# A change to a kernel

A Trainium2 kernel in raw Bass. Each change is traced through the code before it is run; then its result is given, and at the end why.

## The inputs

From the reference program:

~~~python
kernel_name = 'mk_sandwich_d2_jaxref_r8_d471f6'
~~~

The reference program's inputs, by name, type and shape:

~~~text
L0_attn_x: float32 [2, 1024, 128]
L0_attn_Wq: float32 [128, 128]
L0_attn_Wk: float32 [128, 128]
L0_attn_Wv: float32 [128, 128]
L0_attn_Wproj: float32 [128, 128]
L0_attn_bproj: float32 [128]
L0_attn_Wpre: float32 [128, 128]
L0_attn_bpre: float32 [128]
L0_attn_pi: float32 [1]
L0_ffn_router_weight: float32 [8, 128]
L0_ffn_ff_pre_act_weight: float32 [8, 512, 128]
L0_ffn_gate_weight: float32 [8, 512, 128]
L0_ffn_ff_post_act_weight: float32 [8, 128, 512]
L1_attn_Wq: float32 [128, 128]
L1_attn_Wk: float32 [32, 128]
L1_attn_Wv: float32 [32, 128]
L1_attn_Wo: float32 [128, 128]
L1_attn_E: float32 [255, 8]
L1_ffn_fc1_A: float32 [32, 128, 64]
L1_ffn_fc1_B: float32 [32, 64, 512]
L1_ffn_fc2_A: float32 [32, 512, 64]
L1_ffn_fc2_B: float32 [32, 64, 128]
L1_ffn_fc1_logits: float32 [32]
L1_ffn_fc2_logits: float32 [32]
~~~

## The kernel

This version passes the check below. Parts that the changes do not touch are left out, as marked.

~~~python
from contextlib import ExitStack, contextmanager
import concourse.bass as bass
from concourse import mybir
from concourse.alu_op_type import AluOpType as ALU
P = 128
B, N, C = 2, 1024, 128
TOK = B * N
NT = TOK // P
QT_N = N // P
H, DH = 16, 8
SPLIT = 3
KR = SPLIT * SPLIT * DH
E, DFF, TOPK = 8, 512, 2
CAP = -(-5 * TOK * TOPK // (4 * E))
FT = DFF // P
CH = 512
NCH = TOK // CH
TC = CH // P
EPS_LN = 1e-5
EPS_MOE = 1.1920929e-07
BAND = 512
# ... lines 22 to 25 left out
F32 = mybir.dt.float32
# ... lines 27 to 29 left out
SCORE_SCALE = DH ** -0.5
class Chain:
    def __init__(self, eng, sem):
        self.eng, self.sem, self.n = eng, sem, 0
    def __call__(self, ins):
        self.n += 1
        ins.then_inc(self.sem, 1)
        self.eng.wait_ge(self.sem, self.n)
class Phase:
    def __init__(self, nc, tag):
        self.nc, self.tag, self.ctx, self.sems = nc, tag, ExitStack(), []
    def sb(self, name, shape, dt=F32):
        return self.ctx.enter_context(self.nc.sbuf_tensor(f"{self.tag}_{name}", shape, dt))
    def pb(self, name, shape, dt=F32):
        return self.ctx.enter_context(self.nc.psum_tensor(f"{self.tag}_{name}", shape, dt))
    def sem(self, name):
        s = self.nc.alloc_semaphore(f"{self.tag}_{name}")
        self.sems.append(s)
        return s
@contextmanager
def phase(nc, tag):
    ph = Phase(nc, tag)
# ... lines 52 to 55 left out
def spread(ap, shape):
    return ap.to_broadcast(shape)
def layer_norm(nc, tag, src, dst=None, add_to=None):
    with phase(nc, tag) as ph:
        xc, sq = ph.sb("xc", [P, NT, C]), ph.sb("sq", [P, NT, C])
        mean, var, rstd = (ph.sb(n, [P, NT]) for n in ("mean", "var", "rstd"))
        s_var, s_std, s_own = ph.sem("var"), ph.sem("std"), ph.sem("own")
        full = [P, NT, C]
        with nc.Block() as block:
            @block.vector
            def _(dve):
                own = Chain(dve, s_own)
                own(nc.vector.reduce_sum(mean[:], src[:], AX))
                own(nc.vector.tensor_scalar(mean[:], mean[:], 1.0 / C, None, ALU.mult))
                own(nc.vector.tensor_tensor(xc[:], src[:], spread(mean[:].unsqueeze(2), full), ALU.subtract))
                own(nc.vector.tensor_tensor(sq[:], xc[:], xc[:], ALU.mult))
                own(nc.vector.reduce_sum(var[:], sq[:], AX))
                nc.vector.tensor_scalar(var[:], var[:], 1.0 / C, EPS_LN, ALU.mult, ALU.add).then_inc(s_var, 1)
                dve.wait_ge(s_std, 1)
                own(nc.vector.reciprocal(rstd[:], var[:]))
                scale = spread(rstd[:].unsqueeze(2), full)
                if add_to is None:
                    own(nc.vector.tensor_tensor(dst[:], xc[:], scale, ALU.mult))
                else:
                    own(nc.vector.tensor_tensor(sq[:], xc[:], scale, ALU.mult))
                    own(nc.vector.tensor_tensor(add_to[:], add_to[:], sq[:], ALU.add))
# ... lines 82 to 85 left out
def split(nc, own, f, parts):
    for i in range(SPLIT):
        own(nc.vector.tensor_copy(parts[:, i], f))
        if i < SPLIT - 1:
            own(nc.vector.tensor_tensor(f, f, parts[:, i], ALU.subtract))
def project(nc, tag, b, xn, w, gkv, QT, KT, V, idf, idb, pre=None, efar=None):
    nvar = 3 if efar is not None else 1
    wide, kw = H * DH, gkv * DH
    nf, nk, width = wide + nvar * kw, nvar * gkv, wide + 2 * kw
    with phase(nc, tag) as ph:
# ... lines 96 to 98 left out
        Qx = ph.sb("Qx", [P, 2, H, SPLIT, SPLIT, DH], BF16)
        Kx = ph.sb("Kx", [P, 2, nk, SPLIT, SPLIT, DH], BF16)
        psT = ph.pb("psT", [P, 2, 512])
        psQ = ph.pb("psQ", [P, 2, 512])
        psX = ph.pb("psX", [P, 4, 8, P], BF16)
        (s_t, s_xT, s_qkv, s_pm, s_pre, s_v, s_f, s_split, s_qx, s_kx, s_xq, s_xk, s_eq, s_ek, s_own) = (
            ph.sem(n) for n in "t xT qkv pm pre v f split qx kx xq xk eq ek own".split())
        with nc.Block() as block:
            @block.tensor
            def _(pe):
                def rows(n):
# ... lines 110 to 112 left out
                    nc.tensor.transpose(psT[:, s, 0:P], xn[:, b * QT_N + n, :], idf[:]).then_inc(s_t, 1)
# ... lines 114 to 117 left out
                    if pre:
                        nc.tensor.matmul(psT[:, s, P:2 * P], pre[0][:], xT[:, s, :], start=True, stop=True).then_inc(s_pm, 1)
                def across(n):
# ... lines 121 to 124 left out
                    for h in range(H):
# ... lines 126 to 139 left out
            def _(act):
                for n in range(QT_N + 1):
                    s = n % 2
                    if n < QT_N:
                        act.wait_ge(s_t, n + 1)
                        nc.scalar.activation(xT[:, s, :], psT[:, s, 0:P], ACT.Copy).then_inc(s_xT, 1)
                        act.wait_ge(s_f, n + 1)
                        nc.scalar.activation(V[:, n, :, 0:DH], psQ[:, s, wide + kw:width].rearrange("p (g d) -> p g d", d=DH),
                                             ACT.Copy).then_inc(s_v, 1)
                        if pre:
                            act.wait_ge(s_pm, n + 1)
                            nc.scalar.activation(pre[2][:, n * P:(n + 1) * P], psT[:, s, P:2 * P], ACT.Silu,
                                                 bias=pre[1][:, 0:1]).then_inc(s_pre, 1)
                    if n:
                        act.wait_ge(s_xq, n)
                        nc.scalar.activation(QT[0:KR, :, (n - 1) * P:n * P], psX[0:KR, 0:2].rearrange("p a h t -> p (a h) t"),
                                             ACT.Copy).then_inc(s_eq, 1)
            @block.vector
            def _(dve):
                own = Chain(dve, s_own)
                for n in range(QT_N + 1):
                    s = n % 2
                    if n < QT_N:
                        dve.wait_ge(s_qkv, n + 1)
                        own(nc.vector.tensor_scalar(f[:, s, 0:wide], psQ[:, s, 0:wide], -SCORE_SCALE, None, ALU.mult))
                        if efar is not None:
                            for j in range(2):
                                own(nc.vector.tensor_tensor(f[:, s, wide + (j + 1) * kw:wide + (j + 2) * kw],
                                                            psQ[:, s, wide:wide + kw], efar[:, j, :], ALU.add))
                        nc.vector.tensor_copy(f[:, s, wide:wide + kw], psQ[:, s, wide:wide + kw]).then_inc(s_f, 1)
                        dve.wait_ge(s_f, n + 1)
                        if n >= 2:
                            dve.wait_ge(s_kx, n - 1)
                        split(nc, own, f[:, s, :], parts[:, s])
# ... lines 174 to 176 left out
                        for i in range(SPLIT):
                            last = nc.vector.tensor_copy(
                                Qx[:, s, :, i], spread(parts[:, s, i, 0:wide].rearrange("p (h d) -> p h d", d=DH).unsqueeze(2),
                                                       [P, H, SPLIT, DH]))
                        last.then_inc(s_qx, 1)
                    if n:
                        dve.wait_ge(s_xk, n)
                        nc.vector.tensor_copy(
                            KT[0:KR, :, (n - 1) * P:n * P],
                            psX[0:KR, 2:4].rearrange("p a h t -> p (a h) t")[:, 0:nk, :]).then_inc(s_ek, 1)
            @block.gpsimd
            def _(pool):
                for n in range(QT_N):
# ... lines 190 to 193 left out
                    for j in range(SPLIT):
                        last = nc.gpsimd.tensor_copy(
                            Kx[:, s, :, :, j], spread(parts[:, s, j, wide:nf].rearrange("p (g d) -> p g d", d=DH).unsqueeze(2),
                                                      [P, nk, SPLIT, DH]))
                    last.then_inc(s_kx, 1)
def shared_logits(nc, tag, preT, negpi, L):
    with phase(nc, tag) as ph:
        ps = ph.pb("ps", [P, 2, N])
        s_mm, s_even, s_odd = ph.sem("mm"), ph.sem("even"), ph.sem("odd")
        with nc.Block() as block:
            @block.tensor
            def _(pe):
                for t in range(QT_N):
                    if t >= 2:
                        pe.wait_ge(s_odd if t % 2 else s_even, t // 2)
                    for c in range(N // 512):
                        last = nc.tensor.matmul(ps[:, t % 2, c * 512:(c + 1) * 512], preT[:, t * P:(t + 1) * P],
                                                preT[:, c * 512:(c + 1) * 512], start=True, stop=True)
                    last.then_inc(s_mm, 1)
            @block.scalar
            def _(act):
                for t in range(0, QT_N, 2):
                    act.wait_ge(s_mm, t + 1)
                    nc.scalar.activation(L[:, t, :], ps[:, 0, :], ACT.Copy, scale=negpi[:, 0:1]).then_inc(s_even, 1)
            @block.vector
            def _(dve):
# ... lines 220 to 239 stand in the diff
            psE = ph.pb("psE", [P, BAND])
            s_e, s_rows = ph.sem("e"), ph.sem("rows")
            s_wr = [ph.sem(f"wr{i}") for i in range(4)]
            s_bias = [ph.sem(f"bias{i}") for i in range(QT_N)]
        with nc.Block() as block:
            @block.tensor
            def _(pe):
                def scores(h, qt, u):
                    if not (type(u) is int and u == 0):
                        pe.wait_ge(s_z, u)
                    for var, k0, k1 in segments(qt):
                        kh = h if gkv == H else var * gkv + h // RPT
                        last = nc.tensor.matmul(psS[:, k0:k1], QT[0:KR, h, qt * P:(qt + 1) * P], KT[0:KR, kh, k0:k1],
                                                start=True, stop=True)
                    last.then_inc(s_s, 1)
                def relative(h, qt, v):
# ... lines 256 to 277 stand in the diff
                            scores(h + 1, qt + 2 - QT_N, u + 2)
# ... lines 279 to 287 stand in the diff
                scores(0, 0, 0)
                scores(0, 1, 1)
                head(0, first=True)
# ... lines 291 to 308 stand in the diff
                        dve.wait_ge(s_s, u + 1)
                        nc.vector.memset(touch[:, 0, qt:qt + 1], 0.0)
                        if rel:
                            dve.wait_ge(s_bias[qt], h * 16 + 16)
# ... lines 313 to 335 stand in the diff
                def gather(v, slot, reuse):
                    if reuse is not None:
                        act.wait_ge(s_wr[slot], reuse)
                    act.wait_ge(s_e, v + 1)
                    nc.scalar.activation(rows[:, slot, :], psE[:], ACT.Copy).then_inc(s_rows, 1)
# ... lines 341 to 348 stand in the diff
                    for qt in range(QT_N):
                        gather(qt, qt % 4, 16 if qt >= 4 else None)
                with act.Fori(0, H - 1) as h:
                    head(h)
                head(H - 1, final=True)
            if rel:
                @block.sync
                def _(sp):
                    def store(h, qt):
                        sp.wait_ge(s_rows, h * QT_N + (qt + 1))
                        sp.dma_start(scratch[qt], rows[:, qt % 4, :]).then_inc(s_wr[qt % 4], 16)
                    def fetch(h, qt):
                        sp.wait_ge(s_wr[qt % 4], h * 32 + (16 if qt < 4 else 32))
                        lo, hi = max(qt - 1, 0), min(qt + 2, QT_N)
                        src = scratch[qt]
                        skew = bass.AP(src.tensor, src.offset + 255 - P * (qt - lo), [[BAND - 1, P], [1, (hi - lo) * P]])
                        sp.dma_start(A[:, qt, lo * P:hi * P], skew).then_inc(s_bias[qt], 16)
                    def head(h, first=False):
                        for qt in range(QT_N):
                            store(h, qt)
                            if qt >= 2:
                                fetch(h, qt - 2)
                            elif not first:
                                fetch(h - 1, qt - 2 + QT_N)
                    head(0, first=True)
                    with sp.Fori(1, H) as h:
                        head(h)
                    for qt in (QT_N - 2, QT_N - 1):
                        fetch(H - 1, qt)
                    for qt in range(QT_N):
                        sp.wait_ge(s_bias[qt], 16 * H)
def output_projection(nc, tag, attn, w, y, idf, residual=None, bias=None):
    with phase(nc, tag) as ph:
        aT = ph.sb("aT", [P, 2, CH])
        psT = ph.pb("psT", [P, 2, CH])
        psY = ph.pb("psY", [P, 2, TC, C])
        s_t, s_aT, s_y, s_out, s_own = (ph.sem(n) for n in "t aT y out own".split())
        with nc.Block() as block:
            @block.tensor
            def _(pe):
                for g in range(NCH + 1):
                    if g < NCH:
                        for t in range(TC):
                            last = nc.tensor.transpose(psT[:, g % 2, t * P:(t + 1) * P], attn[:, g * TC + t, :], idf[:])
                        last.then_inc(s_t, 1)
# ... lines 394 to 402 left out
            def _(act):
                for g in range(NCH):
                    act.wait_ge(s_t, g + 1)
                    if g >= 2:
                        act.wait_ge(s_y, g - 1)
                    nc.scalar.activation(aT[:, g % 2, :], psT[:, g % 2, :], ACT.Copy).then_inc(s_aT, 1)
            @block.vector
            def _(dve):
                own = Chain(dve, s_own)
                if bias is not None:
                    own(nc.vector.tensor_tensor(residual[:], residual[:], spread(bias[:].unsqueeze(1), [P, NT, C]), ALU.add))
                for g in range(NCH):
# ... lines 415 to 418 left out
                    else:
                        nc.vector.tensor_tensor(out, psY[:, g % 2], residual[:, g * TC:(g + 1) * TC, :], ALU.add).then_inc(s_out, 1)
def to_columns(nc, tag, xn, hT, idf, router=None, logits=None):
    with phase(nc, tag) as ph:
        psT = ph.pb("psT", [P, 2, CH])
        psL = ph.pb("psL", [P, NT, E])
        s_t, s_h, s_l, s_done = (ph.sem(n) for n in "t h l done".split())
        with nc.Block() as block:
            @block.tensor
            def _(pe):
                for g in range(NCH):
                    if g >= 2:
                        pe.wait_ge(s_h, g - 1)
                    for t in range(TC):
                        last = nc.tensor.transpose(psT[:, g % 2, t * P:(t + 1) * P], xn[:, g * TC + t, :], idf[:])
                    last.then_inc(s_t, 1)
# ... lines 435 to 440 left out
            def _(act):
                for g in range(NCH):
                    act.wait_ge(s_t, g + 1)
                    nc.scalar.activation(hT[:, g * CH:(g + 1) * CH], psT[:, g % 2, :], ACT.Copy).then_inc(s_h, 1)
# ... lines 445 to 449 left out
def route(nc, tag, logits, kw, con):
    full = [P, NT, E]
    flat = "p t e -> p (t e)"
    with phase(nc, tag) as ph:
        p, pick, cand, w, sel, key = (ph.sb(n, full) for n in "p pick cand w sel key".split())
        r = ph.sb("r", [P, NT])
        r2 = ph.sb("r2", [P, NT])
        wide = ph.sb("wide", [P, NT, E, HI])
        col = ph.sb("col", [P, TOK])
        junk = ph.sb("junk", [P, TOK])
        ok, thr, cnt, hot, lo, unit, step, tmp = (ph.sb(n, [P, 1]) for n in "ok thr cnt hot lo unit step tmp".split())
        thrw = ph.sb("thrw", [P, P])
        thrt = ph.sb("thrt", [P, E])
        gt, eq = ph.sb("gt", full), ph.sb("eq", full)
        gtb, eqb = ph.sb("gtb", full, BF16), ph.sb("eqb", full, BF16)
        tot = ph.sb("tot", [P, 2, E, NT])
        acc = ph.sb("acc", [P, 2, E, NT])
        left = ph.sb("left", [P, E])
        rank = ph.sb("rank", full)
        psW = ph.pb("psW", [P, TOK])
        psN = ph.pb("psN", [P, 512])
        psR = ph.pb("psR", [P, 2, NT * E])
        psG = ph.pb("psG", [P, NT * E])
        s_own, s_exp, s_arg, s_wide, s_col, s_ok, s_n, s_thr, s_cmp, s_pre = (
            ph.sem(n) for n in "own exp arg wide col ok n thr cmp pre".split())
        rev, jfac, onehot0, blk, sub, ones, sel16 = (con[n] for n in "rev jfac j blk below ones sel16".split())
        STAGES = 8
        with nc.Block() as block:
            @block.vector
            def _(dve):
                v = nc.vector
                own = Chain(dve, s_own)
                ew = lambda a: spread(a[:].unsqueeze(2), full)
                own(v.reduce_max(r[:], logits[:], AX))
                v.tensor_tensor(p[:], logits[:], ew(r), ALU.subtract).then_inc(s_arg, 1)
                dve.wait_ge(s_exp, 1)
                own(v.reduce_sum(r[:], p[:], AX))
                own(v.reciprocal(r[:], r[:]))
                own(v.tensor_tensor(p[:], p[:], ew(r), ALU.mult))
                own(v.tensor_copy(cand[:], p[:]))
                for k in range(TOPK):
                    own(v.reduce_max(r[:], cand[:], AX))
                    own(v.tensor_tensor(pick[:], cand[:], ew(r), ALU.is_equal))
                    own(v.tensor_tensor(pick[:], pick[:], spread(rev[:].unsqueeze(1), full), ALU.mult))
# ... lines 494 to 497 left out
                    else:
                        own(v.tensor_tensor(sel[:], sel[:], pick[:], ALU.add))
                    own(v.scalar_tensor_tensor(out=cand[:], in0=pick[:], scalar=-4.0, in1=cand[:], op0=ALU.mult, op1=ALU.add))
                own(v.tensor_tensor(w[:], p[:], sel[:], ALU.mult))
                own(v.reduce_sum(r[:], w[:], AX))
                own(v.tensor_scalar(r[:], r[:], EPS_MOE, None, ALU.max))
                own(v.reciprocal(r[:], r[:]))
                own(v.tensor_tensor(w[:], w[:], ew(r), ALU.mult))
                own(v.tensor_scalar(cand[:], sel[:], -1.0, None, ALU.add))
                own(v.tensor_tensor(key[:], w[:], cand[:], ALU.add))
                v.tensor_copy(wide[:], spread(key[:].unsqueeze(3), [P, NT, E, HI])).then_inc(s_wide, 1)
                dve.wait_ge(s_col, 1)
                own(v.tensor_copy(col[:], psW[:]))
                for st in range(STAGES):
                    if st == 0:
                        own(v.tensor_copy(thr[:], jfac[:, 0:1]))
                    elif st == 1:
                        own(v.tensor_tensor(thr[:], lo[:], jfac[:, 1:2], ALU.mult))
                    else:
                        shift = 2.0 ** -4 if st < STAGES - 1 else 2.0 ** -3
                        if st == 2:
                            own(v.tensor_scalar(step[:], lo[:], shift, None, ALU.mult))
                        else:
                            own(v.tensor_scalar(step[:], step[:], shift, None, ALU.mult))
                        own(v.scalar_tensor_tensor(out=thr[:], in0=step[:], scalar=onehot0[:, 0:1], in1=lo[:], op0=ALU.mult, op1=ALU.add))
                    own(v.tensor_scalar(junk[:], col[:], thr[:, 0:1], None, ALU.is_ge, ALU.add, accum_out=cnt[:, 0:1]))
                    v.tensor_scalar(ok[:], cnt[:], float(CAP), None, ALU.is_ge).then_inc(s_ok, 1)
                    dve.wait_ge(s_n, 2 * st + 1 if st < 2 else st + 3)
                    if st < 2:
                        own(v.tensor_scalar(hot[:], psN[:, 0:1], onehot0[:, 0:1], -1.0, ALU.subtract, ALU.add))
                        own(v.tensor_scalar(hot[:], hot[:], 0.0, None, ALU.is_equal))
                        v.tensor_tensor(hot[:], hot[:], thr[:], ALU.mult).then_inc(s_ok, 1)
                        dve.wait_ge(s_n, 2 * st + 2)
                        own(v.tensor_copy(lo[:], psN[:, 0:1]))
                    else:
                        own(v.tensor_scalar(tmp[:], psN[:, 0:1], -1.0, None, ALU.add))
                        own(v.scalar_tensor_tensor(out=lo[:], in0=tmp[:], scalar=step[:, 0:1], in1=lo[:], op0=ALU.mult, op1=ALU.add))
                v.tensor_copy(thrw[:], spread(lo[:], [P, P])).then_inc(s_thr, 1)
                dve.wait_ge(s_n, STAGES + 3)
                own(v.tensor_copy(thrt[:], psN[:, 0:E]))
                te = spread(thrt[:].unsqueeze(1), full)
# ... lines 539 to 543 left out
                own(v.tensor_copy(tot[:, 0], psG[:].rearrange("p (t e) -> p e t", e=E)))
                own(v.reduce_sum(left[:], tot[:, 0], AX))
                own(v.tensor_scalar(left[:], left[:], -1.0, float(CAP), ALU.mult, ALU.add))
                own(v.tensor_copy(acc[:, 0], psR[:, 1, :].rearrange("p (t e) -> p e t", e=E)))
                own(v.tensor_copy(tot[:, 1], acc[:, 0]))
                a, k = 0, 1
                while k < NT:
                    own(v.tensor_copy(acc[:, 1 - a, :, 0:k], acc[:, a, :, 0:k]))
                    own(v.tensor_tensor(acc[:, 1 - a, :, k:NT], acc[:, a, :, k:NT], acc[:, a, :, 0:NT - k], ALU.add))
                    a, k = 1 - a, 2 * k
                own(v.tensor_tensor(acc[:, a], acc[:, a], tot[:, 1], ALU.subtract))
                own(v.tensor_tensor(rank[:], psR[:, 0, :].rearrange("p (t e) -> p t e", e=E), acc[:, a].rearrange("p e t -> p t e"), ALU.add))
                own(v.tensor_tensor(rank[:], rank[:], spread(left[:].unsqueeze(1), full), ALU.is_lt))
                own(v.tensor_tensor(eq[:], eq[:], rank[:], ALU.mult))
                own(v.tensor_tensor(gt[:], gt[:], eq[:], ALU.add))
                own(v.tensor_tensor(w[:], w[:], gt[:], ALU.mult))
                own(v.tensor_tensor(w[:], w[:], sel[:], ALU.mult))
                own(v.reduce_sum(r2[:], w[:], AX))
                own(v.tensor_scalar(r2[:], r2[:], EPS_MOE, None, ALU.max))
                own(v.reciprocal(r2[:], r2[:]))
                own(v.tensor_tensor(kw[:], w[:], ew(r2), ALU.mult))
            @block.scalar
            def _(act):
                act.wait_ge(s_arg, 1)
                nc.scalar.activation(p[:], p[:], ACT.Exp).then_inc(s_exp, 1)
            @block.tensor
            def _(pe):
                pe.wait_ge(s_wide, 1)
                for t in range(NT):
                    last = nc.tensor.transpose(psW[:, t * P:(t + 1) * P], wide[:, t].rearrange("p e j -> p (e j)"), con["idf"][:])
# ... lines 574 to 584 left out
                nc.tensor.matmul(psN[:, 0:E], thrw[:], sel16[:], start=True, stop=True).then_inc(s_n, 1)
                pe.wait_ge(s_cmp, 1)
                nc.tensor.matmul(psG[:], ones[:], gtb[:].rearrange(flat), start=True, stop=True)
                nc.tensor.matmul(psR[:, 0, :], sub[:], eqb[:].rearrange(flat), start=True, stop=True)
                nc.tensor.matmul(psR[:, 1, :], ones[:], eqb[:].rearrange(flat), start=True, stop=True).then_inc(s_pre, 1)
def experts(nc, tag, hT, kw, acc, wp, wg, wo):
    with phase(nc, tag) as ph:
# ... lines 592 to 595 left out
        psP, psG = ph.pb("psP", [P, 2, CH]), ph.pb("psG", [P, 2, CH])
        psO = ph.pb("psO", [P, 2, TC, C])
        s_w = [ph.sem("w0"), ph.sem("w1")]
        s_pg, s_sg, s_y, s_o, s_acc, s_used, s_zero = (ph.sem(n) for n in "pg sg y o acc used zero".split())
        with nc.Block() as block:
            @block.sync
            def _(sp):
# ... lines 603 to 608 left out
                with sp.Fori(1, E // 2) as i:
# ... lines 610 to 613 left out
            def _(pe):
# ... lines 615 to 621 left out
                def back(i, s, c):
# ... lines 623 to 626 left out
                    for t in range(TC):
                        for f in range(FT):
                            last = nc.tensor.matmul(psO[:, c % 2, t, :], y[:, c % 2, f, t * P:(t + 1) * P], WO[:, s, f, :],
                                                    start=f == 0, stop=f == FT - 1)
                    last.then_inc(s_o, 1)
                    if c == NCH - 1:
                        pe.sem_inc(s_used, 0) if False else None
                def pair(i, first=False):
                    for s in range(2):
                        pe.wait_ge(s_w[s], i * 48 + 48)
                        for c in range(NCH):
                            for f in range(FT):
                                hidden(i, s, c, f)
                                if f == 1:
                                    if c:
                                        back(i, s, c - 1)
                                    elif s:
                                        back(i, 0, NCH - 1)
                                    elif not first:
                                        back(i - 1, 1, NCH - 1)
                pair(0, first=True)
                with pe.Fori(1, E // 2) as i:
                    pair(i)
                back(E // 2 - 1, 1, NCH - 1)
            @block.scalar
            def _(act):
                with act.Fori(0, E // 2) as i:
# ... lines 654 to 657 left out
            def _(dve):
                nc.vector.memset(acc[:], 0.0).then_inc(s_zero, 1)
                dve.wait_ge(s_zero, 1)
                def add(i, s, c):
                    q = i * 8 + (s * 4 + c)
                    dve.wait_ge(s_o, q + 1)
                    for t in range(TC):
                        n = c * TC + t
                        nc.vector.scalar_tensor_tensor(
                            out=acc[:, n, :], in0=psO[:, c % 2, t, :], scalar=kw[:, n, bass.ds(i * 2 + s, 1)],
                            in1=acc[:, n, :], op0=ALU.mult, op1=ALU.add).then_inc(s_acc, 1)
                    if c == NCH - 1:
                        nc.vector.engine_nop().then_inc(s_used, 1)
                def pair(i, first=False):
                    for s in range(2):
                        for c in range(NCH):
                            for f in range(FT):
                                k = i * 32 + (s * 16 + c * 4 + f)
                                dve.wait_ge(s_sg, k + 1)
                                nc.vector.tensor_tensor(y[:, c % 2, f, :], psP[:, f % 2, :], sg[:, f % 2, :], ALU.mult).then_inc(s_y, 1)
                                if f == 3:
                                    if c:
                                        add(i, s, c - 1)
                                    elif s:
                                        add(i, 0, NCH - 1)
                                    elif not first:
                                        add(i - 1, 1, NCH - 1)
                pair(0, first=True)
                with dve.Fori(1, E // 2) as i:
                    pair(i)
                add(E // 2 - 1, 1, NCH - 1)
def compose(nc, tag, W1, W2, a1, b1, a2, b2, logit_rows, logit_all):
    with phase(nc, tag) as ph:
# ... lines 691 to 694 left out
        ps1, ps2 = ph.pb("ps1", [P, DFF]), ph.pb("ps2", [P, FT, 512])
        s_l, s_a1, s_b1, s_a2, s_b2, s_own, s_arg, s_exp, s_sc, s_mm, s_done = (
            ph.sem(n) for n in "l a1 b1 a2 b2 own arg exp sc mm done".split())
        tiles = lambda x: x.rearrange("(k p) n -> p k n", p=P)
        with nc.Block() as block:
# ... lines 700 to 708 left out
            def _(dve):
# ... lines 710 to 713 left out
                own(v.tensor_tensor(la[:], la[:], spread(mx[:].unsqueeze(2), [P, 2, 32]), ALU.subtract))
                v.tensor_tensor(lr[:], lr[:], spread(mx[:].unsqueeze(2), [P, 2, KT_C]), ALU.subtract).then_inc(s_arg, 1)
                dve.wait_ge(s_exp, 2)
                own(v.reduce_sum(sm[:], la[:], AX))
                own(v.reciprocal(sm[:], sm[:]))
                own(v.tensor_tensor(lr[:], lr[:], spread(sm[:].unsqueeze(2), [P, 2, KT_C]), ALU.mult))
                dve.wait_ge(s_a1, 16)
                v.tensor_tensor(A1[:], A1[:], spread(lr[:, 0].unsqueeze(2), [P, KT_C, C]), ALU.mult).then_inc(s_sc, 1)
                dve.wait_ge(s_b2, 16)
                v.tensor_tensor(B2[:], B2[:], spread(lr[:, 1].unsqueeze(2), [P, KT_C, C]), ALU.mult).then_inc(s_sc, 1)
# ... lines 724 to 728 left out
            def _(act):
                act.wait_ge(s_arg, 1)
                nc.scalar.activation(la[:], la[:], ACT.Exp).then_inc(s_exp, 1)
                nc.scalar.activation(lr[:], lr[:], ACT.Exp).then_inc(s_exp, 1)
# ... lines 733 to 746 left out
def feed_forward(nc, tag, hT, W1, W2, y):
    with phase(nc, tag) as ph:
        g = ph.sb("g", [P, 2, FT, CH])
        psH = ph.pb("psH", [P, 2, CH])
        psY = ph.pb("psY", [P, 2, TC, C])
        s_h, s_g, s_y, s_out = (ph.sem(n) for n in "h g y out".split())
# ... lines 753 to 773 left out
            def _(act):
                for c in range(NCH):
                    if c >= 2:
                        act.wait_ge(s_y, c - 1)
                    for f in range(FT):
                        act.wait_ge(s_h, c * FT + f + 1)
                        nc.scalar.activation(g[:, c % 2, f, :], psH[:, f % 2, :], ACT.Gelu_apprx_tanh).then_inc(s_g, 1)
            @block.vector
            def _(dve):
                for c in range(NCH):
                    dve.wait_ge(s_y, c + 1)
                    nc.vector.tensor_copy(y[:, c * TC:(c + 1) * TC, :], psY[:, c % 2]).then_inc(s_out, 1)
def sandwich(nc: bass.Bass, x, wqkv0, wpre, bpre, wproj, bproj, pi, router, moe_pre, moe_gate, moe_post,
             wqkv1, wo1, far, band, a1, b1, a2, b2, logit_rows, logit_all, con_f, out):
    keep = ExitStack()
    sb = lambda name, shape, dt=F32: keep.enter_context(nc.sbuf_tensor(name, shape, dt))
    scratch = nc.dram_tensor("relative_rows", (QT_N, P, BAND), F32, kind="Internal").ap()
    x_rows = x.rearrange("(t p) c -> p t c", p=P)
    out_rows = out.rearrange("(t p) c -> p t c", p=P)
    X, y, hT = sb("X", [P, NT, C]), sb("y", [P, NT, C]), sb("hT", [P, TOK])
# ... lines 794 to 802 stand in the diff
            @block.sync
            def _(sp):
                sp.dma_start(X[:], x_rows).then_inc(s_x, 16)
                sp.dma_start(cf[:], con_f).then_inc(s_x, 16)
                sp.wait_ge(s_x, 32)
            @block.gpsimd
            def _(pool):
                g = nc.gpsimd
                n = 0
                for t, val in ((idf, 0.0), (idb, 0.0), (blk, 1.0), (below, 1.0), (ones, 1.0)):
                    g.memset(t[:], val).then_inc(s_id, 1)
                    n += 1
                pool.wait_ge(s_id, n)
                for t in (idf, idb):
                    g.affine_select(out=t[:], in_=t[:], compare_op=ALU.not_equal, fill=1.0, base=0,
                                    pattern=[[-1, P]], channel_multiplier=1).then_inc(s_id, 1)
                    n += 1
                g.affine_select(out=below[:], in_=below[:], compare_op=ALU.is_gt, fill=0.0, base=0,
                                pattern=[[1, P]], channel_multiplier=-1).then_inc(s_id, 1)
                n += 1
# ... lines 823 to 830 left out
    with phase(nc, "a0") as ph:
# ... lines 832 to 834 left out
        s_in, s_pi = ph.sem("in"), ph.sem("pi")
        with nc.Block() as block:
            @block.sync
            def _(sp):
                for dst, src in ((w, wqkv0), (wp, wpre), (wo, wproj), (bp, bpre), (bo, bproj), (npi, pi)):
                    sp.dma_start(dst[:], src).then_inc(s_in, 16)
                sp.wait_ge(s_in, 96)
            @block.vector
            def _(dve):
                dve.wait_ge(s_in, 96)
                nc.vector.tensor_scalar(npi[:], npi[:], -(C ** -0.5), None, ALU.mult).then_inc(s_pi, 1)
                dve.wait_ge(s_pi, 1)
        layer_norm(nc, "n0", X, dst=xn)
        for b in range(B):
            with phase(nc, f"a0b{b}") as pb_:
                QT, KT = pb_.sb("QT", [P, H, N], BF16), pb_.sb("KT", [P, H, N], BF16)
                V = pb_.sb("V", [P, QT_N, H, DH + 1])
                L = pb_.sb("L", [P, QT_N, N])
                preT = pb_.sb("preT", [P, N])
                s_one = pb_.sem("one")
                with nc.Block() as block:
                    @block.gpsimd
                    def _(pool):
                        nc.gpsimd.memset(V[:, :, :, DH:DH + 1], 1.0).then_inc(s_one, 1)
# ... lines 859 to 865 stand in the diff
        xn = ph.sb("xn", [P, NT, C])
        logits, kw = ph.sb("logits", [P, NT, E]), ph.sb("kw", [P, NT, E])
        rt = ph.sb("rt", [P, E])
        s_in = ph.sem("in")
        with nc.Block() as block:
            @block.sync
            def _(sp):
                sp.dma_start(rt[:], router).then_inc(s_in, 16)
                sp.wait_ge(s_in, 16)
        layer_norm(nc, "n1", X, dst=xn)
        to_columns(nc, "c1", xn, hT, idf, router=rt, logits=logits)
        route(nc, "r1", logits, kw, con)
        experts(nc, "x1", hT, kw, y, moe_pre, moe_gate, moe_post)
        layer_norm(nc, "m1", y, add_to=X)
    compose(nc, "w", W1, W2, a1, b1, a2, b2, logit_rows, logit_all)
    GKV = far.shape[1] // (2 * DH)
    with phase(nc, "a1") as ph:
        xn = hT[:].rearrange("p (t c) -> p t c", c=C)
        w, wo = ph.sb("w", [P, wqkv1.shape[1]]), ph.sb("wo", [P, C])
        ef = ph.sb("ef", [P, 2, GKV * DH])
        eb = ph.sb("eb", [P, BAND // P, DH])
        ebp = ph.sb("ebp", [P, SPLIT, BAND // P, DH], BF16)
        ebx = ph.sb("ebx", [P, BAND // P, SPLIT, SPLIT, DH], BF16)
        EBT = ph.sb("EBT", [P, BAND], BF16)
        with phase(nc, "band") as pw:
            psB = pw.pb("psB", [P, BAND // P, P], BF16)
            s_in, s_own, s_x, s_t = (pw.sem(n) for n in "in own x t".split())
            with nc.Block() as block:
# ... lines 894 to 900 left out
                def _(dve):
                    own = Chain(dve, s_own)
                    dve.wait_ge(s_in, 64)
                    split(nc, own, eb[:], ebp)
                    for j in range(SPLIT):
                        last = nc.vector.tensor_copy(ebx[:, :, :, j], spread(ebp[:, j].unsqueeze(2), [P, BAND // P, SPLIT, DH]))
                    last.then_inc(s_x, 1)
                    dve.wait_ge(s_t, 1)
                    own(nc.vector.tensor_copy(EBT[0:KR, :], psB[0:KR].rearrange("p t k -> p (t k)")))
                @block.tensor
                def _(pe):
# ... lines 912 to 914 left out
                    last.then_inc(s_t, 1)
        layer_norm(nc, "n2", X, dst=xn)
        def segments(qt):
            cuts = [0, max(qt - 1, 0) * P, min(qt + 2, QT_N) * P, N]
            found = []
            for var, k0, k1 in ((1, cuts[0], cuts[1]), (0, cuts[1], cuts[2]), (2, cuts[2], cuts[3])):
                for a, z in ((k0, min(k1, 512)), (max(k0, 512), k1)):
                    if a < z:
                        found.append((var, a, z))
            return found
        for b in range(B):
            with phase(nc, f"a1b{b}") as pb_:
                QT, KT = pb_.sb("QT", [P, H, N], BF16), pb_.sb("KT", [P, 3 * GKV, N], BF16)
                V = pb_.sb("V", [P, QT_N, GKV, DH + 1])
                A = pb_.sb("A", [P, QT_N, N])
                s_one, s_zero = pb_.sem("one"), pb_.sem("zero")
                with nc.Block() as block:
                    @block.gpsimd
                    def _(pool):
                        nc.gpsimd.memset(V[:, :, :, DH:DH + 1], 1.0).then_inc(s_one, 1)
                        pool.wait_ge(s_one, 1)
                    @block.vector
                    def _(dve):
# ... lines 938 to 944 stand in the diff
        xn = ph.sb("xn", [P, NT, C])
        layer_norm(nc, "n3", X, dst=xn)
        to_columns(nc, "c3", xn, hT, idf)
        feed_forward(nc, "g3", hT, W1, W2, y)
        layer_norm(nc, "m3", y, add_to=X)
    with phase(nc, "store") as ph:
        s_out = ph.sem("out")
        with nc.Block() as block:
            @block.sync
            def _(sp):
                sp.dma_start(out_rows, X[:]).then_inc(s_out, 16)
                sp.wait_ge(s_out, 16)
    keep.close()
def kernel(**inputs):
    import numpy as np
    import concourse.bacc as bacc
    from concourse.bass_utils import run_bass_kernel_spmd as run
    a = {k: np.asarray(v) for k, v in inputs.items()}
    heads = a["L1_attn_E"].shape[1]
    rel = a["L1_attn_E"]
    last = rel.shape[0] - 1
    band = rel[np.clip(255 - np.arange(BAND), -(last // 2), last // 2) + last // 2]
    groups = a["L1_attn_Wk"].shape[0] // heads
# ... lines 968 to 979 stand in the diff
    ins = {
        "x": a["L0_attn_x"].reshape(TOK, C),
        "wqkv0": np.concatenate([a["L0_attn_Wq"], a["L0_attn_Wk"], a["L0_attn_Wv"]], 1),
        "wpre": a["L0_attn_Wpre"], "bpre": a["L0_attn_bpre"].reshape(C, 1),
        "wproj": a["L0_attn_Wproj"], "bproj": row(a["L0_attn_bproj"]), "pi": row(a["L0_attn_pi"]),
        "router": a["L0_ffn_router_weight"].T,
        "moe_pre": a["L0_ffn_ff_pre_act_weight"].transpose(0, 2, 1),
        "moe_gate": a["L0_ffn_gate_weight"].transpose(0, 2, 1),
        "moe_post": a["L0_ffn_ff_post_act_weight"].transpose(0, 2, 1),
        "wqkv1": np.concatenate([a["L1_attn_Wq"], a["L1_attn_Wk"], a["L1_attn_Wv"]], 0).T,
        "wo1": a["L1_attn_Wo"].T, "far": row(far), "band": band,
        "a1": rank(a["L1_ffn_fc1_A"]), "b1": a["L1_ffn_fc1_B"].reshape(RANK_ROWS, -1),
        "a2": rank(a["L1_ffn_fc2_A"]), "b2": a["L1_ffn_fc2_B"].reshape(RANK_ROWS, -1),
        "logit_rows": np.stack([np.repeat(v, per).reshape(KT_C, P).T for v in lg], 1),
        "logit_all": np.stack([row(v) for v in lg], 1),
        "con_f": consts,
    }
    nc = bacc.Bacc("TRN2", target_bir_lowering=False, num_devices=1)
    arrays, args = {}, []
    for name, v in ins.items():
        v = np.ascontiguousarray(v)
# ... lines 1001 to 1005 left out
    return r.results[0]["out_x"].reshape(B, N, C)
~~~

## The check

Each version is built for the chip and then run in the instruction-level simulator with its race detector on. The run must end, and the outputs must be finite and agree with the reference within bounds. A version can fail by a data race, a semaphore race, a deadlock, NaN or inf, wrong values, a read of memory that it has not written, or a refusal by the build. The simulator fills memory that was never written with NaN and refuses most reads of bytes that still belong to an earlier tile.

## Change 1, to the kernel above

~~~diff
--- before.py
+++ after.py
@@ -220,20 +220,25 @@
                 for t in range(1, QT_N, 2):
                     dve.wait_ge(s_mm, t + 1)
                     nc.vector.tensor_scalar(L[:, t, :], ps[:, 1, :], negpi[:, 0:1], None, ALU.mult).then_inc(s_odd, 1)
-def attend(nc, tag, b, QT, KT, gkv, V, A, attn, idf, segments, rel=None):
-    NO = 1 if rel else 2
-    GS = QT_N // NO
+def attend(nc, tag, b, QT, KT, gkv, V, A, attn, con, segments, rel=None):
+    GS = 4
     RPT = H // gkv
+    idf, fold = con["idf"], con["fold"]
     with phase(nc, tag) as ph:
         Z = ph.sb("Z", [P, 2, N])
         Pt = ph.sb("Pt", [P, 2, N])
         m = ph.sb("m", [P, 2])
         touch = ph.sb("touch", [P, 3, QT_N])
-        rz = ph.sb("rz", [P, QT_N])
+        touchv = ph.sb("touchv", [P, 1])
+        rz = ph.sb("rz", [P, GS])
+        Vh = ph.sb("Vh", [P, QT_N, 32])
+        Os = ph.sb("Os", [P, 2, GS * P])
         psS = ph.pb("psS", [P, N])
-        psT = ph.pb("psT", [P, 2, N])
-        psO = ph.pb("psO", [P, NO, 512])
-        (s_s, s_z, s_sub, s_t, s_exp, s_pv, s_rz, s_ofree) = (ph.sem(n) for n in "s z sub t exp pv rz ofree".split())
+        psT = ph.pb("psT", [P, 2, N // 2])
+        psO = ph.pb("psO", [P, 2, GS * P])
+        psF = ph.pb("psF", [P, GS, P])
+        (s_s, s_z, s_sub, s_t, s_exp, s_pv, s_vh, s_os, s_f, s_rz, s_div, s_clear) = (
+            ph.sem(n) for n in "s z sub t exp pv vh os f rz div clear".split())
         if rel:
             EBT, scratch = rel
             rows = ph.sb("rows", [P, 4, BAND])
@@ -256,22 +261,36 @@
                     if not (type(v) is int and v == 0):
                         pe.wait_ge(s_rows, v)
                     nc.tensor.matmul(psE[:], QT[0:KR, h, qt * P:(qt + 1) * P], EBT[0:KR, :], start=True, stop=True).then_inc(s_e, 1)
-                def values(h, qt, u):
-                    if qt % GS == 0:
-                        pe.wait_ge(s_ofree, h * NO + (qt // GS + 1))
-                    pe.wait_ge(s_exp, u + 1)
+                def values(h, qt, u, first):
+                    g, t = qt // GS, qt % GS
+                    if qt == 0:
+                        pe.wait_ge(s_vh, h + 1)
+                    if t == 0 and not first:
+                        pe.wait_ge(s_os, h * 2 + (g - 1))
+                    pe.wait_ge(s_exp, u * 2 + 2)
                     for kt in range(QT_N):
-                        last = nc.tensor.matmul(psO[:, qt // GS, (qt % GS) * 16:(qt % GS) * 16 + DH + 1],
-                                                Pt[:, qt % 2, kt * P:(kt + 1) * P], V[:, kt, h if gkv == H else h // RPT, :],
-                                                start=kt == 0, stop=kt == QT_N - 1)
+                        j = kt % 4
+                        last = nc.tensor.matmul(psO[32 * j:32 * j + 32, g, t * P:(t + 1) * P], Vh[:, kt, :],
+                                                Pt[:, qt % 2, kt * P:(kt + 1) * P], start=kt < 4, stop=kt >= 4)
                     last.then_inc(s_pv, 1)
+                def to_rows(h, g, first=False):
+                    pe.wait_ge(s_os, h * 2 + (g + 1))
+                    if not first:
+                        pe.wait_ge(s_div, h * 2 + g)
+                    for t in range(GS):
+                        last = nc.tensor.matmul(psF[:, t, 0:DH + 1], Os[:, g, t * P:(t + 1) * P], fold[:], start=True, stop=True)
+                    last.then_inc(s_f, 1)
                 def head(h, first=False, final=False):
                     for qt in range(QT_N):
                         u = h * QT_N + qt
                         pe.wait_ge(s_sub, u + 1)
-                        for kt in range(QT_N):
-                            last = nc.tensor.transpose(psT[:, qt % 2, kt * P:(kt + 1) * P], Z[:, qt % 2, kt * P:(kt + 1) * P], idf[:])
-                        last.then_inc(s_t, 1)
+                        for half in range(2):
+                            if not (first and qt == 0):
+                                pe.wait_ge(s_exp, u * 2 + (half - 1))
+                            for k in range(4):
+                                kt = half * 4 + k
+                                last = nc.tensor.transpose(psT[:, half, k * P:(k + 1) * P], Z[:, qt % 2, kt * P:(kt + 1) * P], idf[:])
+                            last.then_inc(s_t, 1)
                         if qt + 2 < QT_N:
                             scores(h, qt + 2, u + 2)
                         elif not final:
@@ -279,9 +298,13 @@
                         if rel and not final:
                             relative(h + 1, qt, u + QT_N)
                         if qt:
-                            values(h, qt - 1, u - 1)
+                            values(h, qt - 1, u - 1, first)
                         elif not first:
-                            values(h - 1, QT_N - 1, u - 1)
+                            values(h - 1, QT_N - 1, u - 1, first)
+                        if qt == 3 and not first:
+                            to_rows(h - 1, 1)
+                        if qt == 7:
+                            to_rows(h, 0, first)
                 if rel:
                     for qt in range(QT_N):
                         relative(0, qt, qt)
@@ -291,18 +314,19 @@
                 with pe.Fori(1, H - 1) as h:
                     head(h)
                 head(H - 1, final=True)
-                values(H - 1, QT_N - 1, H * QT_N - 1)
+                values(H - 1, QT_N - 1, H * QT_N - 1, False)
+                to_rows(H - 1, 1)
             @block.vector
             def _(dve):
-                dve.sem_inc(s_ofree, NO)
+                def copy_out(h, g):
+                    dve.wait_ge(s_pv, h * QT_N + (g + 1) * GS)
+                    nc.vector.tensor_copy(Os[:, g, :], psO[:, g, :]).then_inc(s_os, 1)
                 def divide(h, g):
-                    dve.wait_ge(s_pv, h * QT_N + (g + 1) * GS)
-                    o = psO[:, g, 0:GS * 16].rearrange("p (t c) -> p t c", c=16)
-                    nc.vector.reciprocal(rz[:, 0:GS], o[:, :, DH]).then_inc(s_rz, 1)
-                    dve.wait_ge(s_rz, h * NO + (g + 1))
-                    nc.vector.tensor_tensor(attn[:, b * QT_N + g * GS:b * QT_N + (g + 1) * GS, bass.ts(h, DH)], o[:, :, 0:DH],
-                                            spread(rz[:, 0:GS].unsqueeze(2), [P, GS, DH]), ALU.mult).then_inc(s_ofree, 1)
-                    dve.wait_ge(s_ofree, h * NO + (g + 1 + NO))
+                    dve.wait_ge(s_f, h * 2 + (g + 1))
+                    nc.vector.reciprocal(rz[:], psF[:, :, DH]).then_inc(s_rz, 1)
+                    dve.wait_ge(s_rz, h * 2 + (g + 1))
+                    nc.vector.tensor_tensor(attn[:, b * QT_N + g * GS:b * QT_N + (g + 1) * GS, bass.ts(h, DH)], psF[:, :, 0:DH],
+                                            spread(rz[:].unsqueeze(2), [P, GS, DH]), ALU.mult).then_inc(s_div, 1)
                 def head(h, first=False):
                     for qt in range(QT_N):
                         u = h * QT_N + qt
@@ -313,23 +337,37 @@
                             nc.vector.memset(touch[:, 1, qt:qt + 1], 0.0)
                         nc.vector.tensor_tensor_reduce(out=Z[:, qt % 2, :], in0=psS[:], in1=A[:, qt, :], scale=1.0, scalar=3e38,
                                                        op0=ALU.add, op1=ALU.min, accum_out=m[:, qt % 2:qt % 2 + 1]).then_inc(s_z, 1)
-                        if qt % GS == 2:
-                            if qt > 2:
-                                divide(h, qt // GS - 1)
-                            elif not first:
-                                divide(h - 1, NO - 1)
+                        if qt == 6:
+                            copy_out(h, 0)
+                        if not first:
+                            if qt == 1:
+                                divide(h - 1, 0)
+                            if qt == 2:
+                                copy_out(h - 1, 1)
+                            if qt == 5:
+                                divide(h - 1, 1)
                 head(0, first=True)
                 with dve.Fori(1, H) as h:
                     head(h)
-                divide(H - 1, NO - 1)
+                divide(H - 1, 0)
+                copy_out(H - 1, 1)
+                divide(H - 1, 1)
             @block.gpsimd
             def _(pool):
-                def head(h):
+                nc.gpsimd.memset(Vh[:], 0.0).then_inc(s_clear, 1)
+                pool.wait_ge(s_clear, 1)
+                def head(h, first=False):
                     for qt in range(QT_N):
                         pool.wait_ge(s_z, h * QT_N + (qt + 1))
                         nc.gpsimd.tensor_tensor(touch[:, 2, qt:qt + 1], m[:, qt % 2:qt % 2 + 1], m[:, qt % 2:qt % 2 + 1], ALU.add)
                         nc.gpsimd.tensor_scalar(Z[:, qt % 2, :], Z[:, qt % 2, :], -1.0, m[:, qt % 2:qt % 2 + 1], ALU.mult, ALU.add).then_inc(s_sub, 1)
-                with pool.Fori(0, H) as h:
+                        if qt == 1:
+                            if not first:
+                                pool.wait_ge(s_pv, h * QT_N)
+                                nc.gpsimd.tensor_tensor(touchv[:], Vh[:, 0, 31:32], Vh[:, 0, 31:32], ALU.add)
+                            nc.gpsimd.tensor_copy(Vh[:, :, 0:DH + 1], V[:, :, h if gkv == H else h // RPT, :]).then_inc(s_vh, 1)
+                head(0, first=True)
+                with pool.Fori(1, H) as h:
                     head(h)
             @block.scalar
             def _(act):
@@ -341,8 +379,10 @@
                 def head(h, final=False):
                     for qt in range(QT_N):
                         u = h * QT_N + qt
-                        act.wait_ge(s_t, u + 1)
-                        nc.scalar.activation(Pt[:, qt % 2, :], psT[:, qt % 2, :], ACT.Exp).then_inc(s_exp, 1)
+                        for half in range(2):
+                            act.wait_ge(s_t, u * 2 + (half + 1))
+                            nc.scalar.activation(Pt[:, qt % 2, half * (N // 2):(half + 1) * (N // 2)], psT[:, half, :],
+                                                 ACT.Exp).then_inc(s_exp, 1)
                         if rel and not final:
                             gather(u + QT_N, qt % 4, h * 32 + (32 if qt < 4 else 48))
                 if rel:
@@ -794,9 +834,10 @@
     W1, W2 = sb("W1", [P, DFF]), sb("W2", [P, FT, C])
     idf, idb = sb("idf", [P, P]), sb("idb", [P, P], BF16)
     blk, below, ones = sb("blk", [P, P]), sb("below", [P, P], BF16), sb("ones", [P, P], BF16)
-    cf = sb("cf", [P, 3 + E + E])
+    cf = sb("cf", [P, 3 + E + E + DH + 1])
     con = {"idf": idf, "blk": blk, "below": below, "ones": ones, "j": cf[:, 0:1], "jfac": cf[:, 1:3],
-           "rev": cf[:, 3:3 + E], "sel16": cf[:, 3 + E:3 + 2 * E]}
+           "rev": cf[:, 3:3 + E], "sel16": cf[:, 3 + E:3 + 2 * E],
+           "fold": cf[:, 3 + 2 * E:3 + 2 * E + DH + 1]}
     with phase(nc, "load") as ph:
         s_x, s_c, s_id = ph.sem("x"), ph.sem("c"), ph.sem("id")
         with nc.Block() as block:
@@ -859,7 +900,7 @@
                         pool.wait_ge(s_one, 1)
                 project(nc, f"p0{b}", b, xn, w, H, QT, KT, V, idf, idb, pre=(wp, bp, preT))
                 shared_logits(nc, f"l0{b}", preT, npi, L)
-                attend(nc, f"t0{b}", b, QT, KT, H, V, L, y, idf, lambda qt: [(0, 0, 512), (0, 512, 1024)])
+                attend(nc, f"t0{b}", b, QT, KT, H, V, L, y, con, lambda qt: [(0, 0, 512), (0, 512, 1024)])
         output_projection(nc, "o0", y, wo, y, idf, residual=xn, bias=bo)
         layer_norm(nc, "m0", y, add_to=X)
     with phase(nc, "e") as ph:
@@ -938,7 +979,7 @@
                         nc.vector.memset(A[:], 0.0).then_inc(s_zero, 1)
                         dve.wait_ge(s_zero, 1)
                 project(nc, f"p1{b}", b, xn, w, GKV, QT, KT, V, idf, idb, efar=ef)
-                attend(nc, f"t1{b}", b, QT, KT, GKV, V, A, y, idf, segments, rel=(EBT, scratch))
+                attend(nc, f"t1{b}", b, QT, KT, GKV, V, A, y, con, segments, rel=(EBT, scratch))
         output_projection(nc, "o1", y, wo, y, idf)
         layer_norm(nc, "m2", y, add_to=X)
     with phase(nc, "f") as ph:
@@ -968,12 +1009,14 @@
     far = np.concatenate([np.tile(rel[last], groups), np.tile(rel[0], groups)])
     row = lambda v: np.broadcast_to(v, (P, v.size))
     j = np.tile(np.arange(HI, dtype=np.float32), P // HI)
-    consts = np.zeros((P, 3 + 2 * E), np.float32)
+    consts = np.zeros((P, 3 + 2 * E + heads + 1), np.float32)
     consts[:, 0] = j
     consts[:, 1] = 2.0 ** (8 * j - 126)
     consts[:, 2] = 2.0 ** np.minimum(j, 8)
     consts[:, 3:3 + E] = E - np.arange(E)
     consts[np.arange(E) * HI, 3 + E + np.arange(E)] = 1.0
+    for q in range(4):
+        consts[32 * q + np.arange(heads + 1), 3 + 2 * E + np.arange(heads + 1)] = 1.0
     rank = lambda v: v.transpose(0, 2, 1).reshape(RANK_ROWS, -1)
     lg = [a["L1_ffn_fc1_logits"], a["L1_ffn_fc2_logits"]]
     per = RANK_ROWS // lg[0].size
~~~

### Trace

1. Hunks in order.
- `attend` head: parameter `idf` becomes `con`; `GS = 4`; `NO` goes. New SBUF `touchv`, `Vh [P,8,32]`, `Os [P,2,512]`; `rz` is `[P,4]`. PSUM: `psT` 2 banks, `psO` 2, new `psF` 1. Semaphores `vh os f div clear` come, `ofree` goes.
- PE: `values` writes 32-partition slices of `psO`; new `to_rows`; `head` transposes in two halves with `s_exp` waits; two `to_rows` call sites and a tail call.
- DVE: `copy_out`, new `divide`, new placement at qt 1, 2, 5, 6, and a tail.
- Pool: `Vh` memset, and a per-head copy of V at qt 1.
- ACT: two half exps per unit.
- `cf` and `consts` widened, `con["fold"]`; two call sites.

2. PSUM space with `rel`: psS 2 + psT 2 + psO 2 + psF 1 (4·128·4 = 2048 bytes) + psE 1 = 8 banks. Without `rel`, 7. It fits. SBUF grows by about 5 KiB against 208 KiB. In the a0 loop the large items are QT 32, KT 32, L 32, Z and Pt 16, X/y/hT 24 and xn 8 KiB, far below the limit.

3. Constants. `heads` is the width of `L1_attn_E`, the same DH = 8 that `eb` uses. The width is 3+16+9 = 28 in both `cf` and `consts`. `fold` is columns 19..27, and `consts[32*q + arange(9), 19 + arange(9)] = 1` puts an identity at the start of each quadrant; all other rows are 0. It is filled by the existing `cf` load before any attend. `fold[:]` on a slice of `cf` has the form of `sel16[:]` in `route`.

4. Arithmetic of `values`. `Vh[:, kt, :]` is stationary (128 keys by 32) and `Pt` moves (128 keys by 128 queries), so the output is 32 by 128 at partitions 32j. For t = 0: kt 0..3 go to quadrants 0..3 with start, kt 4..7 accumulate. Does a start in quadrant 1 clear quadrant 0's bits? The Trainium skill's PSUM page limits the clear to the bank times the quadrants written, so no. The start for t = 1 clears bits of t = 0's finished columns, not their data, and nothing adds to them again. M = 32 fills each quadrant exactly, and the TensorE page allows outputs starting at 0/32/64/96. The page does not single out fp32 column tiles as refused.

5. `to_rows`: `Os[:, g, t*P...]` (128 by 128 queries) times `fold` sums the four quadrants into [query, 9], column 8 being the denominator. Unused rows of Os hold 0, since `Vh` columns 9..31 come from the memset. Every byte of `psO[:, g, :]` read by `copy_out` was written: 4 quadrants of 32 by 4 tiles of 128. `divide` reads only columns 0..8 of each `psF` tile. All finite and written.

6. psT and exp counts. Unit u, half k waits `s_exp` at 2u+k-1; the exp of half k of unit u-1 brings the count to 2(u-1)+k+1, equal. u = 0 has no wait and no earlier reader. u = 8 waits 15 then 16; u = 127 waits 253 then 254. ACT waits `s_t` 2u+1 and 2u+2, matching two increments per unit. The halves are separate banks, so ACT reading half 0 beside PE writing half 1 is no collision.
Is Pt's slot free for unit u? Its last readers are `values` of u-2, issued in step u-1 before these transposes; the TensorE page says matmuls complete in program order, so `s_t` covers them.

7. psO reuse. `copy_out(h,0)` is at DVE qt 6 and brings `s_os` to 2h+1; `copy_out(h,1)` at qt 2 of the next head brings 2h+2. `values` at g = 0 waits 2h-1, the copy of (h-1,0); at g = 1 it waits 2h, the copy of (h-1,1). Head 0 skips both validly. The copy for bank 0 waits `s_pv` 8h+4, then PE writes bank 1 only. No bank is shared in time.

8. psF, Os and rz. `to_rows(h,g)` waits `s_div` at 2h+g, all earlier divides. (0,0) skips; (0,1) waits 1; (1,0) waits 2; (15,1) waits 31. Os slot 0 is rewritten at (h, qt 6) after `divide(h-1,0)` at qt 1 saw `s_f` at 2h-1. Slot 1 is rewritten at (h+1, qt 2) after qt 5 of head h saw `s_f` at 2h. Both are closed.
The removed wait after the multiply: could the next reciprocal overwrite `rz` early? The next divide waits `s_f`, whose `to_rows` waited the previous multiply's `s_div`. That chain closes it. The last multiply is ended only by the block's exit; the last `s_even` in `shared_logits` is likewise never waited, though L is read next.

9. Deadlock, head h = 1.
- DVE unit 9 needs scores(1,1) from PE step (0,7), then `divide(0,0)` needs `s_f` 1 from the same step, which needs `s_os` 1 from DVE (0,6).
- DVE qt 2 needs scores(1,2) and `s_pv` 8, both from PE step (1,0), whose scores wait needs only units 8 and 9.
- PE step 3 `to_rows(0,1)` needs `s_os` 2 (DVE qt 2) and `s_div` 1 (qt 1). DVE qt 5 needs `s_f` 2 from that step; scores(1,5) is issued before it.
- PE step 7 `to_rows(1,0)` needs `s_os` 3 (DVE qt 6) and `s_div` 2 (qt 5).
- DVE qt 6 needs `s_pv` 12 from PE step 4, whose scores wait needs only unit 13, passed already.

Tail: DVE `divide(15,0)` needs `s_f` 31 (PE final step 7); `copy_out(15,1)` needs `s_pv` 128; PE `to_rows(15,1)` needs `s_os` 32 and `s_div` 31; the last divide needs 32. No cycle.

10. Pool. At (h, qt 1) it has already incremented `s_sub` for the unit, then waits `s_pv` 8h, which PE step (h,0) supplies without that pool block. It then writes `Vh` and increments `s_vh` to h+1; `values(h,0)` in PE step 1 waits exactly that. Thus head h-1's last read precedes the overwrite. The memset is closed by `s_clear`. `touchv` reads column 31, a memset zero, and each core reads only its own partitions. All Pool operands are in SBUF. `h // RPT` moves from PE to Pool as a register offset; the same expression still serves `scores`.

11. Relative path. ACT's gather of unit u+8 still follows the exps of u, and `relative` still waits `s_rows`. A's refill still follows `s_z` of u through `s_sub`, `s_t`, exp and gather. Z slot u%2 is still freed because scores(u) follow the transposes of u-2. DVE's copies sit after `s_z` and hold nothing PE awaits earlier.

12. Weighing. No count, bank or size fails. The riskiest new access is the four-quadrant accumulation into one `psO` bank, closed by `start=kt < 4` with the clear confined to a quadrant. Its reader is closed by the `s_pv` wait in `copy_out`. The remaining doubt is builder treatment of fp32 column tiles and a register-offset read on Pool. The forecast is a pass.

Verdict before the run: it passes the check (chance of passing: 84 in 100).

### Result

The version passed the check.

## Why change 1 passed

A near version failed with a data race:

~~~text
RaceCondition: Single-core race (core 0)
READ(t00_m) without proper synchronization with prior op WRITE(t00_m) which is DVE instruction #144, but this READ is only synchronized with DVE instructions through #140.
Prior Instruction I-1733 : DVE TENSOR_TENSOR_REDUCE_ADD_MIN out=[dt.float32@t00_Z_set:[[2048, 128], [1, 1024]], dt.float32@t00_m_set:[[2, 128], [1, 1]]] in=[dt.float32@t00_psS_set:[[1024, 128], [1, 1024]], dt.float32@a0b0_L_set+2048:[[8192, 128], [1, 1024]], 300000000000000000000000000000000000000, 1] isa_opcode=174 verify=True op_name=TENSOR_TENSOR_REDUCE_ADD_MIN rd1_en=True subdim=0 shape=CustomDveShape.TTSS imm2=0.0 row=1 perf_max=0 stateful=False 
[cut]
~~~

From that version to this one:

~~~diff
--- before.py
+++ after.py
@@ -365,5 +365,5 @@
                             if not first:
                                 pool.wait_ge(s_pv, h * QT_N)
-                                nc.gpsimd.tensor_tensor(touchv[:], m[:, 0:1], m[:, 0:1], ALU.add)
+                                nc.gpsimd.tensor_tensor(touchv[:], Vh[:, 0, 31:32], Vh[:, 0, 31:32], ALU.add)
                             nc.gpsimd.tensor_copy(Vh[:, :, 0:DH + 1], V[:, :, h if gkv == H else h // RPT, :]).then_inc(s_vh, 1)
                 head(0, first=True)
~~~

The fragile place is the added Pool line before the `Vh` copy. Pool there holds s_z up to the qt 1 unit and `pool.wait_ge(s_pv, h * QT_N)`. Neither orders it after DVE's qt 2 reduction: scores(h, 2) is issued after the qt 0 transposes, so DVE may write m column 0 again meanwhile.

The near version read `m[:, 0:1]` at that point. Its message names the WRITE as the reduction reading `a0b0_L_set+2048`; at 1024 elements per row that is qt 2, writing m column 0. The READ was synchronized only through #140, the write being #144. The message is cut before the reader, but the `touchv` line is the only one that differs.

The passing line reads `Vh[:, 0, 31:32]`. Only `nc.gpsimd.memset(Vh[:], 0.0)` writes that column, closed by `pool.wait_ge(s_clear, 1)`; the per-head copy writes columns 0 to 8. Pool's other reads of m follow `s_z` for their own unit, and the slot's next write waits on scores that follow that unit's `s_sub`.

The rule, from the message, is that a read must be ordered with the write of the same bytes. No printed line reads `touchv`, so a stale value there would likely not reach an output; not run on a chip.

The trace in hindsight. Step 10 decided it: "`touchv` reads column 31, a memset zero", with "The memset is closed by `s_clear`"; step 5 adds that columns 9..31 come from the memset. The trace ranked the four-quadrant accumulation in `psO` as riskiest, whereas the near version broke at `touchv`. Recounted and correct: 8 PSUM banks with `rel`, `consts` width 28, the `s_exp` waits 15 and 16 at u = 8, `s_div` 31 at the tail. The pass settles, for builder and simulator, the doubts on fp32 column tiles and the register-offset read on Pool. Step 8 rested on unprinted behaviour, the block's exit ending the last multiply; that raised no error in this run.

To carry over. When a dummy instruction is added behind a semaphore wait, check that its operand's bytes are also ordered against every other engine's writes at that point, above all where the operand is a two-slot buffer another engine refills ahead.
